# A change to a kernel

A Trainium2 kernel in raw Bass. Each change is traced through the code before it is run; then its result is given, and at the end why.

## The inputs

From the reference program:

~~~python
kernel_name = 'mk_early_fusion_d1_tok_img2048_r4_60660c'
~~~

The reference program's inputs, by name, type and shape:

~~~text
x: float32 [8, 192, 64, 2]
txt: float32 [8, 128, 512]
L0_tok_log_dt: float32 [192]
L0_tok_B_ri: float32 [192, 64, 2]
L0_tok_inv_A_real: float32 [192, 64]
L0_tok_A_imag: float32 [192, 64]
L0_attn_Wq: float32 [512, 512]
L0_attn_Wk: float32 [128, 512]
L0_attn_Wv: float32 [128, 512]
L0_attn_Wo: float32 [512, 512]
L0_attn_bo: float32 [512]
L0_ffn_w_gate: float32 [2048, 512]
L0_ffn_w_up: float32 [2048, 512]
L0_ffn_w_down: float32 [512, 2048]
~~~

## The kernel

This version passes the check below. Parts that the changes do not touch are left out, as marked.

~~~python
import math
from contextlib import ExitStack
import concourse.bass as bass
from concourse import mybir
F32 = mybir.dt.float32
BF16 = mybir.dt.bfloat16
I32 = mybir.dt.int32
ACT = mybir.ActivationFunctionType
ALU = mybir.AluOpType
AX = mybir.AxisListType
NB = 8
NH = 192
NS = 64
L = 512
TXT = 128
SEQ = NH + TXT
ROUND = 1.5 * 2.0 ** 23
TURN = 6.2831850
LN_EPS = 1e-5
class Chain:
    def __init__(self, eng, sem):
        self.eng, self.sem, self.n, self.base = eng, sem, 0, 0
    def __call__(self, ins):
        self.n += 1
        ins.then_inc(self.sem, 1)
        self.eng.wait_ge(self.sem, self.base + self.n)
    def loop(self, start, i, per):
        self.base, self.n = start + i * per, 0
class Mem:
    def __init__(self, nc, phase=""):
        self.nc, self.phase, self.ctx = nc, phase, ExitStack()
    def sb(self, name, shape, dt=F32):
        return self.ctx.enter_context(self.nc.sbuf_tensor(self.phase + name, shape, dt))
    def ps(self, name, shape, dt=F32):
        return self.ctx.enter_context(self.nc.psum_tensor(self.phase + name, shape, dt))
    def sem(self, name):
        return self.ctx.enter_context(self.nc.semaphore(self.phase + name))
def identities(nc, P):
    m = Mem(nc)
    with m.ctx:
        s = m.sem("id_step")
        with nc.Block() as block:
            @block.gpsimd
            def _(pool):
                nc.gpsimd.memset(P["ident"][:], 0.0).then_inc(s, 1)
                pool.wait_ge(s, 1)
                nc.gpsimd.affine_select(out=P["ident"][:], in_=P["ident"][:], compare_op=ALU.not_equal, fill=1.0,
                                        base=0, pattern=[[-1, 128]], channel_multiplier=1).then_inc(s, 1)
                pool.wait_ge(s, 2)
                nc.gpsimd.tensor_copy(P["identb"][:], P["ident"][:]).then_inc(s, 1)
                pool.wait_ge(s, 3)
                nc.gpsimd.memset(P["cst"][:, 0:1], ROUND)
                nc.gpsimd.memset(P["cst"][:, 1:2], -ROUND)
                nc.gpsimd.memset(P["cst"][:, 2:3], math.pi / 2)
def weights_piece(I, n):
    r = n % 4
    if n < 8:
        return I["w_gate" if n < 4 else "w_up"][512 * r:512 * r + 512, :].rearrange("(i p) f -> p i f", p=128)
    return I["w_down"][128 * r:128 * r + 128, :].rearrange("p (i f) -> p i f", i=4)
def ssm_phase(nc, I, P):
    HH, HP = 2, NH // 2
    NA, NBB, NI = 8, 64, 8
    KSTEP = 8
    NK = HP // (2 * KSTEP)
    F = KSTEP * NS
    m = Mem(nc, "ssm_")
    with m.ctx:
# ... lines 68 to 82 left out
        KC = m.sb("KC", [128, HP, NBB])
        KCf = KC[:].rearrange("p h b -> p (h b)")
        xs = KCf[:, 0:12 * 128].rearrange("p (t f) -> p t f", t=12)
        XD = KCf[:, 12 * 128:12 * 384].rearrange("p (t r d n) -> p t r d n", t=12, r=2, d=2)
# ... lines 87 to 90 left out
        GA, GB = t3[:, 1], t3[:, 0]
        g2 = t3[:, 2]
        PK = [m.ps(f"pk{i}", [128, 512]) for i in range(2)]
        CD = m.ps("CD", [128, 2, NB * NH])
        CDf = CD[:].rearrange("p v x -> p (v x)")
        PS = [PK[0][:], PK[1][:]] + [CDf[:, 512 * i:512 * i + 512] for i in range(6)]
# ... lines 97 to 119 left out
        GRE, GIM, QN = ZI, WC, R1
        S = lambda i: sm[:, i, :]
# ... lines 122 to 129 left out
        DVE_TIME_FACTOR = (1, HH - 1, 1)
        LF, UF = 2 * HH, 2 * HH
        def time_factor(eng, h, u, hh, v):
            return eng.tensor_tensor(
                fac[2 + v][:, u, hh, :].rearrange("p (h i j) -> p h i j", h=KSTEP, i=NI),
                tb[:, v, 0, h, :].unsqueeze(3).to_broadcast([128, KSTEP, NI, 8]),
                tb[:, v, 1, h, :].unsqueeze(2).to_broadcast([128, KSTEP, NI, 8]), ALU.mult)
        with nc.Block() as block:
            @block.sync
            def _(sp):
                sp.dma_start(dt[:], I["log_dt"].partition_broadcast(128)).then_inc(ld, 16)
                for q, name in enumerate(("inv_A", "A_imag")):
                    for d in range(2):
                        sp.dma_start(pA[:, q, :, d, :], I[name].rearrange("(k p) n -> p k n", p=HP)).then_inc(ld, 16)
# ... lines 144 to 159 left out
                sp.wait_ge(s_txt, 16)
            @block.gpsimd
            def _(pool):
                for s, step in enumerate((8, 1, 64)):
                    nc.gpsimd.iota(lvi[:, s, :], pattern=[[step, 8]], base=0, channel_multiplier=0).then_inc(s_iota, 1)
                pool.wait_ge(s_tab, 1)
                with pool.Fori(0, NK) as k:
                    for u in range(2):
                        pool.wait_ge(s_k, k * 2 + u + 1)
                        for hh in range(HH):
                            h = bass.ds(k * 2 * KSTEP + u * KSTEP + hh * HP, KSTEP)
                            for v in range(2):
                                if (u, hh, v) != DVE_TIME_FACTOR:
                                    time_factor(nc.gpsimd, h, u, hh, v).then_inc(s_fu, 1)
            @block.vector
            def _(dve):
# ... lines 176 to 260 left out
                def factors(k, u):
                        dve.wait_ge(s_k, k * 2 + u + 1)
                        for hh in range(HH):
                            h = bass.ds(k * 2 * KSTEP + u * KSTEP + hh * HP, KSTEP)
                            for v, G in enumerate((GA, GB)):
                                tt(fac[v][:, u, hh, :].rearrange("p (h c a) -> p h c a", h=KSTEP, c=NB),
                                   CD[:, v, :].rearrange("p (c h) -> p h c", c=NB)[:, h, :].unsqueeze(3).to_broadcast([128, KSTEP, NB, NA]),
                                   G[:, h, :].unsqueeze(2).to_broadcast([128, KSTEP, NB, NA]), ALU.mult).then_inc(s_fl, 1)
                        if u == DVE_TIME_FACTOR[0]:
                            hh, v = DVE_TIME_FACTOR[1:]
                            time_factor(nc.vector, bass.ds(k * 2 * KSTEP + u * KSTEP + hh * HP, KSTEP), u, hh, v).then_inc(s_fl, 1)
# ... lines 272 to 288 left out
            def _(act):
                A = nc.scalar.activation
# ... lines 291 to 297 left out
                act.wait_ge(s_zr, 2)
                for i, step in enumerate((8, 1, 64)):
                    for j in range(8):
                        A(e3[:, i, :, j], S(ZR), ACT.Exp, scale=float(step * j))
                def copy_weights(n):
                    name, r = aw_rows[n]
                    act.wait_ge(s_at, n + 1)
                    dst, src = P[name][:, :, 128 * r:128 * r + 128], PK[n % 2][:].rearrange("p (c x) -> p c x", c=4)
                    if name in ("wqT", "wkT"):
                        dst, src = dst.rearrange("p c (e h) -> p c h e", e=16), src.rearrange("p c (h e) -> p c h e", e=16)
                    A(dst, src, ACT.Copy, scale=0.25 if name == "wqT" else 1.0).then_inc(s_ac, 1)
# ... lines 309 to 316 left out
                def sum_piece(n):
                    act.wait_ge(s_wl[slot(n)], 16 * (n // 4 + 1))
                    if n:
                        act.wait_ge(s_abs, n)
                    A(junk[:], stg[:, 4 * slot(n):4 * slot(n) + 4, :].rearrange("p t l -> p (t l)"), ACT.Abs,
                      accum_out=P["acc"][:, n // 4, n % 4:n % 4 + 1]).then_inc(s_abs, 1)
# ... lines 323 to 336 left out
                def copy_kernel(k, u):
                    act.wait_ge(s_k, k * 2 + u + 3)
                    nc.scalar.copy(KC[:, bass.ds(k * 2 * KSTEP + u * KSTEP, KSTEP), :],
                                   PS[u][:].rearrange("p (h b) -> p h b", h=KSTEP)).then_inc(s_kc, 1)
# ... lines 341 to 352 left out
            def _(pe):
                T = nc.tensor.transpose
# ... lines 355 to 382 left out
                with pe.Fori(0, NK) as k:
                    for u in range(2):
# ... lines 385 to 387 left out
                        for h in range(KSTEP):
                            for q, (a, b) in enumerate(((0, 2), (0, 3), (1, 2), (1, 3))):
                                for hh in range(HH):
                                    ins = nc.tensor.matmul(PK[u][64 * hh:64 * hh + 64, 64 * h:64 * h + 64],
# ... lines 392 to 402 left out
    def __init__(self, m, name, n):
        self.sem, self.n = m.sem(name), n
    def this(self, b, k=None):
        return (b + 1) * self.n + (self.n if k is None else k)
    def last(self, b, k=None):
        return b * self.n + (self.n if k is None else k)
def attention_phase(nc, I, P, h0d, xhd, D_, h1d, out):
    HEADS, KVH, D, GRP = 32, 8, 16, 4
    NP = KVH // 2
    CH = ((0, 128), (128, 128), (256, 64))
    HEAD = 256
    TAIL = SEQ - HEAD
    TERMS = 6
    KR = D * TERMS
    QSTACK = ((0, 48, 0), (48, 80, 1), (80, 96, 2))
    KSTACK = ((0, 48, 0), (48, 80, 0), (80, 96, 0))
    GH = 2 * GRP
    NT = GH * SEQ // 128
    m = Mem(nc, "attention_")
    with m.ctx:
        at = [0]
        def carve(*shape):
            n = math.prod(shape)
            part = P["room"][:, at[0]:at[0] + n]
            at[0] += n
            names = "abc"[:len(shape)]
            return part.rearrange(f"p ({' '.join(names)}) -> p {' '.join(names)}", **dict(zip(names, shape)))
# ... lines 430 to 437 left out
        rr = m.sb("rr", [128, SEQ])
        qs = [m.sb(f"qs{p}", [KR + 2, GH, SEQ], BF16) for p in range(NP)]
        qsf = [q[:].rearrange("k h t -> k (h t)") for q in qs]
        ks = [m.sb(f"ks{i}", [KR + 2, KVH, SEQ], BF16) for i in range(2)]
        mx = [m.sb(f"mx{i}", [128, NT]) for i in range(2)]
        n1 = [m.sb(f"n1_{i}", [NT, 128], BF16) for i in range(2)]
# ... lines 444 to 447 left out
        ST = [m.ps(f"ST{i}", [128, 2, 512]) for i in range(2)]
        R = m.ps("R", [128, 2, 512])
        OA = m.ps("OA", [128, 512])
        PJ = m.ps("PJ", [128, 512])
        MT = OA[0:NT, 384:512]
        PF = [PJ[:], R[:, 0, :], R[:, 1, :], ST[0][:, 0, :]]
        H0, TX, st = P["H0"], P["TX"], P["st"]
        NTI, HID, HALF = NB * SEQ // 128, 2048, 1024
# ... lines 456 to 459 left out
        DOWN = 16
        ROUNDS = {(6, 0, 1): 16, (6, 1, 1): 17, (6, 3, 1): 18, (7, 0, 1): 19, (7, 1, 7): 20, (7, 1, 8): 21, (7, 2, 7): 22, (7, 2, 8): 23}
        QUANTS = {(6, 0, 5): 16, (6, 1, 5): 17, (7, 0, 7): 18, (7, 0, 9): 19, (7, 2, 0): 20, (7, 2, 2): 21, (7, 3, 0): 22, (7, 3, 2): 23}
        LOADS = {(5, 1): (16,), (5, 2): (17,), (6, 2): (18,), (6, 3): (19,), (7, 1): (20, 21), (7, 2): (22, 23)}
        TURNS = {(5, 0): (15,), (7, 0): (16, 17), (7, 1): (18, 19), (7, 2): (20, 21), (7, 3): (22, 23)}
# ... lines 465 to 475 left out
        PG, PU = [[t[:, i, :] for i in range(2)] for t in ST]
        PX = R[:, 0, :].bitcast(BF16).rearrange("p (c t) -> p c t", c=8)
        PH = [t.bitcast(BF16).rearrange("p (c t) -> p c t", c=8) for t in (R[:, 1, :], OA[:])]
        PD = PJ
# ... lines 480 to 488 left out
        GROUPS = (lambda t: t[:, :, 0], lambda t: t[:, 0, 1:], lambda t: t[:, 1:, 1:])
        s_bn = m.sem("moments_chain")
        s_var = m.sem("variances_ready")
        s_mh = m.sem("exponents_set")
        s_ve = m.sem("variances_offset")
        s_rs = m.sem("rstd_ready")
        s_nb = m.sem("offsets_ready")
        s_nr = m.sem("rows_normalised")
# ... lines 497 to 503 left out
        C = lambda name, n: Count(m, name, n)
# ... lines 505 to 542 left out
        def tiles(eng, tile):
            with eng.Fori(0, (NTI - 4) // 2) as i:
                for u in range(2):
                    tile(i * 2 + 2 + u, i + 1, u, lambda d: True)
            for t in range(NTI - 2, NTI + 2):
                tile(t, t // 2, t % 2, lambda d: 0 <= t + d < NTI)
        def first(tile, t, *between):
            tile(t, t // 2, t % 2, lambda d: 0 <= t + d < NTI, *between)
        def wait(eng, c, value):
            eng.wait_ge(c.sem, value)
        def batches(eng, step):
            step(0, 0, lambda d: 0 <= d < NB, 0)
            with eng.Fori(0, (NB - 4) // 2) as i:
                for u in range(2):
                    step(i * 2 + 1 + u, 1 - u, lambda d: True, None)
            for b in range(NB - 3, NB):
                step(b, b % 2, lambda d: 0 <= b + d < NB, b)
        def wait_moved(eng, c, b, p, before=0):
            wait(eng, c[p % 2], c[p % 2].this(b, 16 * (p // 2 + 1 - before)))
        def group(b, par, p, d):
            k = (p + d) // NP
            return b + k, (par + k) % 2, (p + d) % NP, k
        with nc.Block() as block:
            @block.sync
            def _(sp):
                def load_x(b):
                    bb = bass.ds(b, 1)
                    wait(sp, c_xp, c_xp.last(b))
                    for part, t0, tn in ((0, 0, 128), (1, NH, 128), (2, 128, TAIL)):
                        sp.dma_start(xb[0:tn, part, :], xhd[bb, t0:t0 + tn, :].rearrange("o p l -> (o p) l")).then_inc(c_x.sem, 16)
                def load_residual(b, par):
                    bb = bass.ds(b, 1)
                    wait(sp, c_hs, c_hs.last(b))
                    sp.dma_start(ho[:, 0, :], h0d[bb, 0:128, :].rearrange("o p l -> (o p) l")).then_inc(c_r.sem, 16)
                    sp.dma_start(ho[:, 1, :], I["txt"][bb, :, :].rearrange("o p l -> (o p) l")).then_inc(c_r.sem, 16)
                    if par == 0:
                        wait(sp, c_hsm, c_hsm.last(b))
                    sp.dma_start(ho[64 * par:64 * par + TAIL, 2, :], h0d[bb, 128:NH, :].rearrange("o p l -> (o p) l")).then_inc(c_rm.sem, 16)
                def store_tails(b):
                    wait(sp, c_hm, c_hm.this(b))
                    for k in range(2):
                        sp.dma_start(h1d[bass.ds((b - 1 + k) * SEQ + 128, TAIL), :], ho[64 * k:64 * k + TAIL, 2, :]).then_inc(c_hsm.sem, 16)
                def store_h1(b):
                    for k in range(2):
                        wait(sp, c_h1, c_h1.this(b, k + 1))
                        sp.dma_start(h1d[bass.ds(b * SEQ + NH * k, 128), :], ho[:, k, :]).then_inc(c_hs.sem, 16)
                def store_parts(b, n):
                    wait(sp, c_q3, c_q3.this(b, n + 1))
                    if n == 0:
                        wait(sp, c_kl, c_kl.last(b))
                    else:
                        wait(sp, c_ql[n - 1], c_ql[n - 1].last(b))
                    sp.dma_start(D_["parts"][n].rearrange("s x t -> x s t"), qp[:, n, :, :]).then_inc(c_qd[n].sem, 16)
                def load_queries(b, p):
                    wait(sp, c_s, c_s.last(b, 10 * p + 10))
                    wait(sp, c_qd[p + 1], c_qd[p + 1].this(b))
                    src = D_["parts"][p + 1].rearrange("s (e h) t -> s e (h t)", e=D)
                    for r0, r1, part in QSTACK:
                        for k in range(r0, r1, D):
                            sp.dma_start(qsf[p][k:k + D, :], src[part]).then_inc(c_ql[p].sem, 16)
                def load_keys(b, par):
                    wait(sp, c_s, c_s.last(b, 0))
                    wait(sp, c_qd[0], c_qd[0].this(b))
                    src = D_["parts"][0].rearrange("s (e g) t -> (s e) (g t)", e=D)
                    for r0, r1, x0 in KSTACK:
                        sp.dma_start(ks[par][r0:r1].rearrange("k g t -> k (g t)"), src[x0:x0 + r1 - r0, :]).then_inc(c_kl.sem, 16)
                def load_shifts(b, p):
                    wait(sp, c_nm, c_nm.this(b, 2 * p + 2))
                    for n, part in enumerate((n1, n2)):
                        if n:
                            wait(sp, c_an, c_an.last(b, p + 1))
                        sp.dma_start(qsf[p][KR + n:KR + n + 1, :].rearrange("o (t x) -> o t x", x=128), part[p % 2][:]).then_inc(c_sh[p].sem, 16)
                def store_outputs(b, p):
                    wait(sp, c_oe, c_oe.this(b, 2 * p + 2))
                    wait_moved(sp, c_ol, b, p, 2)
                    wait_moved(sp, c_ul, b, p, 2)
                    sp.dma_start(D_["outs"][p].rearrange("g x t -> x g t"), os_[p % 2][:]).then_inc(c_os[p % 2].sem, 16)
                def load_outputs(b, par, p, last):
                    if last:
                        wait(sp, c_an, c_an.this(b, p - 1))
                    wait_moved(sp, c_os, b, p)
                    src = D_["outs"][p].rearrange("g (j r) t -> g j r t", j=GRP)
                    sp.dma_start(sn[p % 2], src[:, :, D:2 * D, :]).then_inc(c_ul[p % 2].sem, 16)
                    sp.dma_start(aT[par][:, p, :], src[:, :, 0:D, :]).then_inc(c_ol[p % 2].sem, 16)
                def half_at(n):
                    if n < DOWN:
                        return n // 4 % 2, n // 8 * 2 + n % 4 // 2, n % 2
                    return 2, (n - DOWN) // 2, n % 2
                def load_half(n):
                    if n >= 2:
                        sp.wait_ge(s_wq, n - 1)
                    k, r, h = half_at(n)
                    if n < DOWN:
                        src = I["w_up" if k else "w_gate"][512 * r + 256 * h:512 * r + 256 * h + 256, :].rearrange("(i p) f -> p i f", p=128)
                        sp.dma_start(wst[h].rearrange("p (i f) -> p i f", i=2), src).then_inc(s_wl[h], 16)
                    else:
                        sp.dma_start(wst[h], I["w_down"][128 * r:128 * r + 128, HALF * h:HALF * h + HALF]).then_inc(s_wl[h], 16)
                def turn_half(n):
                    k, r, h = half_at(n)
                    sp.wait_ge(s_wq, n + 1)
                    if n == DOWN:
                        wait(sp, c_pj, c_pj.this(NB - 1))
                    dst = P["uT" if k else "gT"][:, r, 8 * h:8 * h + 8, :] if n < DOWN else dT[h][:, :, 128 * r:128 * r + 128]
                    sp.dma_start(dst, wqb[h], transpose=True).then_inc(s_wt[h], 16)
                def load_rows(t, par):
                    sp.dma_start(ha[par], h1d[bass.ds(t * 128, 128), :]).then_inc(ca[par].sem, 16)
                def tile(t, half, par, has):
                    if has(2):
                        wait(sp, c_xq, c_xq.this(t))
                        load_rows(t + 2, par)
                    if has(-2):
                        wait(sp, c_o, c_o.this(t - 2))
                    if has(0):
                        sp.dma_start(hf[par], h1d[bass.ds(t * 128, 128), :]).then_inc(cf[par].sem, 16)
                    if has(-2):
                        sp.dma_start(out[bass.ds((t - 2) * 128, 128), :], oo[par]).then_inc(co[par].sem, 16)
# ... lines 659 to 735 left out
            def _(pe):
                mm = nc.tensor.matmul
                def rows(b, par, p, i):
                    if i == 0:
                        wait(pe, c_ql[p], c_ql[p].this(b))
                        if p == 0:
                            wait(pe, c_kl, c_kl.this(b))
                    for k in range(2):
                        t = 2 * i + k
                        wait(pe, c_mr, c_mr.this(b, NT * p + t - 1))
                        mm(R[:, k, 0:SEQ], qsf[p][0:KR, 128 * t:128 * t + 128], ks[par][0:KR, 2 * p + t // 10, :], start=True, stop=True).then_inc(c_m.sem, 1)
                def transpose_maxima(b, p):
                    wait(pe, c_mr, c_mr.this(b, NT * p + NT))
                    wait(pe, c_oe, c_oe.this(b, 2 * p - 4))
                    nc.tensor.transpose(MT, mx[p % 2][:], P["ident"][:]).then_inc(c_mt.sem, 1)
                def scores(b, par, p, unit):
# ... lines 752 to 756 left out
                    for h in range(2):
                        for gp in ((kind // 2,) if kind < 4 else (0, 1)):
                            g = 2 * p + gp
                            c0, cn = CH[kind % 2] if kind < 4 else CH[2]
                            o = ST[n % 2][:, h, 0:SEQ] if kind < 4 else ST[n % 2][64 * gp:64 * gp + 64, h, 0:SEQ]
                            ins = mm(o, ks[par][:, g, c0:c0 + cn], qs[p][:, GRP * gp + 2 * u + h, :], start=True, stop=True)
                    ins.then_inc(c_s.sem, 1)
                def weighted(b, par, p, gp, ch, behind_shifts):
# ... lines 765 to 781 left out
                def transpose_x(b, c, has_before):
                    if c == 0:
                        wait(pe, c_x, c_x.this(b))
                        if has_before:
                            wait(pe, c_h1, c_h1.this(b - 3))
                    else:
                        wait(pe, c_xT, c_xT.this(b, c))
                    for s, (t0, tn) in enumerate(CH):
                        ins = nc.tensor.transpose(PJ[:, t0:t0 + tn], xb[0:tn, s, 128 * c:128 * c + 128], P["ident"][0:tn, 0:tn])
                    ins.then_inc(c_xp.sem, 1)
                def transpose_first(c):
                    if c == 0:
                        wait(pe, c_x, c_x.this(0))
                    for part, (t0, tn) in enumerate(((0, 96), (96, 96), (NH, 128))):
                        ins = nc.tensor.transpose(PF[c][:, t0:t0 + tn], xb[0:tn, part, 128 * c:128 * c + 128], P["ident"][0:tn, 0:tn])
                    ins.then_inc(c_xp.sem, 1)
# ... lines 798 to 816 left out
                def values(b, i):
                    if i == 0:
                        wait(pe, c_r1, c_r1.this(b, 3))
                    for c in range(4):
                        ins = mm(PJ[:, 128 * i:128 * i + 128], xT[:, c, 128 * i:128 * i + 128], P["wvT"][:, c, :], start=(c == 0), stop=(c == 3))
                    if i == 2:
                        ins.then_inc(c_vp.sem, 1)
# ... lines 824 to 844 left out
                def step(b, par, has, known):
                    for p in range(NP):
# ... lines 847 to 849 left out
                        W = lambda gp, ch: has(kw) and weighted(bw, parw, pw, gp, ch, has(km))
                        T = lambda c: has(1) and transpose_x(b + 1, c, has(-1))
                        Q = lambda n, c: has(1) and project(b + 1, n, c, par, has(-1))
                        V = lambda i: has(1) and values(b + 1, i)
                        O = lambda s, c: has(-1) and project_out(b - 1, 1 - par, s, c, has(1))
                        X = lambda: has(km) and transpose_maxima(bm, pm)
# ... lines 856 to 940 left out
                def gate_up(t, par, n):
                    wait(pe, c_mu, c_mu.this(t, n - 1) if n >= 2 else c_mu.last(t, n + 3))
                    for ps, w in ((PG, "gT"), (PU, "uT")):
                        for c in range(4):
                            ins = mm(ps[n % 2], xqT[par][:, c, :], P[w][:, n, c::4, :], start=(c == 0), stop=(c == 3))
                    ins.then_inc(c_gu.sem, 1)
                def transpose_hidden(t, par, h):
                    wait(pe, c_ht2, c_ht2.this(t, h + 1))
                    wait(pe, c_hc[h], c_hc[h].last(t))
                    for c in range(8):
                        k = 8 * h + c
                        ins = nc.tensor.transpose(PH[h][:, c, :], hq[par][:, 128 * k:128 * k + 128], P["identb"][:])
                    ins.then_inc(c_htp.sem, 1)
                def down(t, par, h):
                    wait(pe, c_hc[h], c_hc[h].this(t))
                    if h == 0:
                        wait(pe, c_o, c_o.this(t - 1))
                    for k in range(8):
                        ins = mm(PD[:], hqT[par][:, 8 * h + k, :], dT[h][:, k, :], start=(h == 0 and k == 0), stop=(h == 1 and k == 7))
                    if h == 1:
                        ins.then_inc(c_dn.sem, 1)
                def transpose_rows(t, par):
                    wait(pe, c_xq, c_xq.this(t))
                    wait(pe, c_xe, c_xe.this(t - 1))
                    for c in range(4):
                        ins = nc.tensor.transpose(PX[:, c, :], xq[par][:, 128 * c:128 * c + 128], P["identb"][:])
                    ins.then_inc(c_xt.sem, 1)
# ... lines 968 to 991 left out
                def project_tile(k):
                    for c in range(4):
                        project_out(NB - 1, 1, k, c, False)
# ... lines 995 to 998 left out
                    pe.wait_ge(q, 16 + 16 * 8)
                first(tile, -1)
                first(tile, 0)
                first(tile, 1, project_tile)
                tiles(pe, tile)
            @block.scalar
            def _(act):
                def copy_x(b, c, first=False):
                    wait(act, c_xp, c_xp.this(b, c + 1))
                    if first:
                        nc.scalar.copy(xT[:, c, 0:128], PF[c][:, 0:128])
                        nc.scalar.copy(xT[:, c, 128:HEAD], PF[c][:, NH:SEQ])
                        tail = PF[c][:, 128:NH]
                    else:
                        nc.scalar.copy(xT[:, c, 0:HEAD], PJ[:, 0:HEAD])
                        tail = PJ[:, HEAD:SEQ]
                    nc.scalar.copy(xT[:, c, HEAD:].rearrange("p (k t) -> p k t", k=2),
                                   tail.unsqueeze(1).to_broadcast([128, 2, TAIL])).then_inc(c_xT.sem, 1)
                def part1(b, n):
                    wait(act, c_qd[n], c_qd[n].last(b))
                    wait(act, c_pj, c_pj.this(b, n + 1))
                    nc.scalar.copy(qp[:, n, 0, :], PJ[:, 0:SEQ]).then_inc(c_q1.sem, 1)
                def part2(b, n):
                    wait(act, c_r1, c_r1.this(b, n + 1))
                    nc.scalar.copy(qp[:, n, 1, :], rr[:]).then_inc(c_q2.sem, 1)
                def values(b, par):
                    wait(act, c_vp, c_vp.this(b))
                    nc.scalar.copy(vt[par][:, :, :, 0:16], PJ[:, 0:384].rearrange("p (s g d) -> p s g d", s=3, g=KVH)).then_inc(c_v.sem, 1)
                def copy_outputs(b, p, gp):
                    if gp == 0:
                        wait_moved(act, c_os, b, p, 1)
                    wait(act, c_av, c_av.this(b, 2 * p + gp + 1))
                    nc.scalar.copy(os_[p % 2][:, gp, :], OA[:, 0:SEQ]).then_inc(c_oe.sem, 1)
                def step(b, par, has, known):
                    for p in range(NP):
                        bw, parw, pw, kw = group(b, par, p, -1)
                        O = lambda gp: has(kw) and copy_outputs(bw, pw, gp)
                        T = lambda c: has(1) and copy_x(b + 1, c)
                        A1 = lambda n: has(1) and part1(b + 1, n)
                        A2 = lambda n: has(1) and part2(b + 1, n)
                        for unit in range(10):
                            n = 10 * p + unit
                            if has(0):
                                if unit == 0:
                                    wait(act, c_av, c_av.last(b, 6 + 2 * p) if p < 2 else c_av.this(b, 2 * (p - 1)))
                                wait(act, c_s, c_s.this(b, n + 1))
                                nc.scalar.activation(pr[p % 2][:, unit // 2, 2 * (unit % 2):2 * (unit % 2) + 2, :],
                                                     ST[n % 2][:, :, 0:SEQ], ACT.Exp).then_inc(c_e.sem, 1)
                            if p == 0:
                                if unit == 2:
                                    O(0)
                                if unit < 4:
                                    T(unit)
                                if unit == 5:
                                    A1(0)
                                elif unit == 6:
                                    A2(0), O(1)
                                elif unit == 8:
                                    A1(1)
                                elif unit == 9:
                                    A2(1)
                            elif p < 3:
                                if unit == 2:
                                    O(0)
                                elif unit == 4:
                                    A1(p + 1)
                                elif unit == 5:
                                    A2(p + 1)
                                elif unit == 6:
                                    O(1)
                                elif unit == 9 and p == 1 and has(1):
                                    values(b + 1, 1 - par)
                            else:
                                if unit == 2:
                                    O(0)
                                elif unit == 3:
                                    A1(4)
                                elif unit == 4:
                                    A2(4)
                                elif unit == 5:
                                    O(1)
                            if known is None and unit == 1:
                                round_half(b * 4 + p - 4, p % 2, 1 - par)
                            elif (known, p, unit) in ROUNDS:
                                n = ROUNDS[known, p, unit]
                                round_half(n, n % 2, 2)
                def round_half(n, h, w):
                    act.wait_ge(s_wl[h], 16 * ((n - h) // 2 + 1) if w == 2 else n * 8 + 16 - 8 * h)
                    nc.scalar.activation(wst[h], wst[h], ACT.Identity, scale=P["inv"][:, w:w + 1], bias=P["cst"][:, 0:1]).then_inc(s_wr, 1)
                def normalise_text(c):
                    nc.scalar.activation(TX[:, c, :], TX[:, c, :], ACT.Identity, scale=rs[:, c:c + 1], bias=nb[:, c:c + 1]).then_inc(s_nr, 1)
                def normalise_rows(c):
                    for k in range(2):
                        n = NB * (k + 1) + c
                        nc.scalar.activation(H0[:, NB * k + c, :], H0[:, NB * k + c, :], ACT.Identity,
                                             scale=rs[0:96, n:n + 1], bias=nb[0:96, n:n + 1]).then_inc(s_nr, 1)
                    act.wait_ge(s_nr, NB - 1 + 2 * c)
                    act.dma_start(xhd[c, 0:NH, :].rearrange("(k p) l -> p k l", p=96),
                                  H0.rearrange("p (k c) l -> p k c l", c=NB)[:, :, c, :]).then_inc(s_x1 if c == 1 else s_xo, 16)
                for v in vt:
                    nc.scalar.activation(v[:, :, :, 16:32], P["ident"][:, 0:1].unsqueeze(2).unsqueeze(3).to_broadcast([128, 3, KVH, 16]),
                                         ACT.Copy, scale=0.0, bias=1.0)
                act.wait_ge(s_tot, 1)
                nc.scalar.activation(P["acc"][:, 0, 0:1], P["cst"][:, 2:3], ACT.Exp)
                for c in range(4):
                    copy_x(0, c, True)
                for n in range(2):
                    part1(0, n)
                    part2(0, n)
                act.wait_ge(s_nb, 1)
                for c in range(1, 4):
                    normalise_text(c)
                part1(0, 2)
                part2(0, 2)
                values(0, 0)
                for c in range(4, NB):
                    normalise_text(c)
                act.wait_ge(s_nr, 7)
                act.dma_start(xhd[1:, NH:, :].rearrange("c p l -> p c l"), TX[:, 1:, :]).then_inc(s_x1, 16)
                act.wait_ge(s_nb, 2)
                act.wait_ge(s_ho, 32)
                normalise_rows(1)
                normalise_rows(2)
                part1(0, 3)
                part2(0, 3)
                normalise_rows(3)
                normalise_rows(4)
                normalise_rows(5)
                part1(0, 4)
                part2(0, 4)
                normalise_rows(6)
                normalise_rows(7)
                act.wait_ge(s_inv, 1)
                act.wait_ge(s_x1, 32)
                act.wait_ge(s_xo, 16 * (NB - 2))
                batches(act, step)
                for gp in range(2):
                    copy_outputs(NB - 1, 3, gp)
                nc.scalar.activation(P["acc"][:, 0, 0:1], P["cst"][:, 2:3], ACT.Silu)
                A = nc.scalar.activation
                def round_hidden(t, par, k):
                    h = slice(1024 * (k // 2), 1024 * (k // 2) + 1024)
                    if k % 2 == 0:
                        if k == 0:
                            wait(act, c_ih, c_ih.this(t))
                        A(hid[par][:, h], hid[par][:, h], ACT.Identity, scale=sc[par][:, IH:IH + 1], bias=P["cst"][:, 0:1]).then_inc(c_ht1.sem, 1)
                    else:
                        wait(act, c_ht1, c_ht1.this(t, k // 2 + 1))
                        A(hq[par][:, h], hid[par][:, h], ACT.Identity, bias=P["cst"][:, 1:2]).then_inc(c_ht2.sem, 1)
                def copy_hidden(t, par, h):
                    wait(act, c_htp, c_htp.this(t, h + 1))
                    nc.scalar.copy(hqT[par][:, 8 * h:8 * h + 8, :], PH[h]).then_inc(c_hc[h].sem, 1)
                def tile(t, half, par, has):
                    if has(-2):
                        copy_hidden(t - 2, par, 1)
                    for n in range(4):
                        if has(-1):
                            if n == 3:
                                copy_hidden(t - 1, 1 - par, 0)
                            for k in ((0,), (1, 2), (3,), ())[n]:
                                round_hidden(t - 1, 1 - par, k)
                        if has(0):
                            wait(act, c_gu, c_gu.this(t, n + 1))
                            A(sg[n % 2], PG[n % 2], ACT.Silu, scale=sc[par][:, SXG:SXG + 1]).then_inc(c_si.sem, 1)
                act.wait_ge(s_wq, 24)
                first(tile, 0)
                first(tile, 1)
                tiles(act, tile)
            @block.gpsimd
            def _(pool):
                tt = nc.gpsimd.tensor_tensor
                def part3(b, n):
                    wait(pool, c_q2, c_q2.this(b, n + 1))
                    tt(qp[:, n, 2, :], rr[:], qp[:, n, 1, :], ALU.subtract).then_inc(c_q3.sem, 1)
                def normalise(b, par, p):
                    wait_moved(pool, c_ol, b, p)
                    wait(pool, c_rc, c_rc.this(b, p + 1))
                    if par == 0 and p == 0:
                        wait(pool, c_wm, c_wm.last(b))
                    tt(aT[par][:, p, 0:HEAD], aT[par][:, p, 0:HEAD], sn[p % 2][:, 0:HEAD], ALU.mult)
                    tt(tl[:, p, TAIL * par:TAIL * par + TAIL], aT[par][:, p, HEAD:], sn[p % 2][:, HEAD:], ALU.mult).then_inc(c_an.sem, 1)
                def step(b, par, has, known):
                    for p in range(NP):
                        bo, paro, po, ko = group(b, par, p, -2)
                        if has(1):
                            part3(b + 1, p + 1 if p else 0)
                        if p == 0 and has(1):
                            part3(b + 1, 1)
                        if has(ko):
                            normalise(bo, paro, po)
                def rstd(g):
                    pool.wait_ge(s_var, g + 1)
                    v, r = GROUPS[g](mvg[:, :, :, 1]), GROUPS[g](rsg)
                    nc.gpsimd.tensor_scalar(r, v, LN_EPS, None, ALU.add).then_inc(s_ve, 1)
                    pool.wait_ge(s_ve, g + 1)
                    tt(r, r, GROUPS[g](mh[:].rearrange("p (g c) -> p g c", c=NB)), ALU.pow).then_inc(s_rs, 1)
                nc.gpsimd.memset(mh[:], -0.5).then_inc(s_mh, 1)
                pool.wait_ge(s_mh, 1)
                rstd(0)
                rstd(1)
                part3(0, 0)
                part3(0, 1)
                part3(0, 2)
                rstd(2)
                part3(0, 3)
                part3(0, 4)
                batches(pool, step)
                def tile(t, half, par, has):
                    if has(2):
                        s = lambda k: sc[par][:, k:k + 1]
                        wait(pool, ca[par], ca[par].this(half + 1))
                        tt(ha[par], ha[par], bias, ALU.add).then_inc(c_ab.sem, 1)
                    if has(0):
                        wait(pool, cf[par], cf[par].this(half))
                        tt(hf[par], hf[par], bias, ALU.add).then_inc(c_fb.sem, 1)
                    if has(2):
                        wait(pool, c_ag, c_ag.this(t + 2))
                        tt(s(VE), s(VAR), s(VE), ALU.add).then_inc(c_ve.sem, 1)
                        wait(pool, c_ve, c_ve.this(t + 2))
                        tt(s(RS), s(VE), mh[:, 0:1], ALU.pow).then_inc(c_rs.sem, 1)
                        tt(hc[par], ha[par], s(MEAN).to_broadcast([128, L]), ALU.subtract).then_inc(c_ce.sem, 1)
                pool.wait_ge(s_bo, 16)
                first(tile, -2)
                normalise(NB - 1, 1, 2)
                first(tile, -1)
                normalise(NB - 1, 1, 3)
                first(tile, 0)
                first(tile, 1)
                tiles(pool, tile)
            @block.vector
            def _(dve):
                tt = nc.vector.tensor_tensor
                def rest1(b, n):
                    wait(dve, c_q1, c_q1.this(b, n + 1))
                    wait(dve, c_q3, c_q3.this(b, n))
                    tt(rr[:], PJ[:, 0:SEQ], qp[:, n, 0, :], ALU.subtract).then_inc(c_r1.sem, 1)
                def maximum(b, p, i):
                    if i == 0:
                        wait(dve, c_mt, c_mt.this(b, p - 1) if p >= 2 else c_mt.last(b, p + 3))
                    for t in range(2 * i, 2 * i + 2):
                        wait(dve, c_m, c_m.this(b, NT * p + t + 1))
                        nc.vector.reduce_max(mx[p % 2][:, t:t + 1], R[:, t % 2, 0:SEQ], axis=AX.X).then_inc(c_mr.sem, 1)
                def shifts(b, p):
                    wait(dve, c_mt, c_mt.this(b, p + 1))
                    wait(dve, c_sh[(p - 2) % NP], c_sh[(p - 2) % NP].this(b) if p >= 2 else c_sh[p + 2].last(b))
                    a, c = n1[p % 2], n2[p % 2]
                    nc.vector.tensor_scalar(a[:], MT, -1.0, None, ALU.mult).then_inc(c_nm.sem, 1)
                    wait(dve, c_nm, c_nm.this(b, 2 * p + 1))
                    nc.vector.scalar_tensor_tensor(c[:], MT, -1.0, a[:], ALU.mult, ALU.subtract).then_inc(c_nm.sem, 1)
                def invert(b, p, k):
                    if k == 0:
                        wait_moved(dve, c_ul, b, p)
                    part = sn[p % 2][:, 80 * k:80 * k + 80]
                    ins = nc.vector.reciprocal(part, part)
                    if k == 3:
                        ins.then_inc(c_rc.sem, 1)
                def add_residual(b, k):
                    if k == 0:
                        wait(dve, c_r, c_r.this(b))
                    wait(dve, c_wo, c_wo.this(b, k + 1))
                    tt(ho[:, k, :], PJ[:], ho[:, k, :], ALU.add).then_inc(c_h1.sem, 1)
                def add_tails(b):
                    wait(dve, c_rm, c_rm.this(b))
                    wait(dve, c_wm, c_wm.this(b))
                    tt(ho[:, 2, :], PJ[:], ho[:, 2, :], ALU.add).then_inc(c_hm.sem, 2)
                def step(b, par, has, known):
                    for p in range(NP):
                        br, parr, pr_, kr = group(b, par, p, 2)
                        bm, parm, pm, km = group(b, par, p, 1)
                        bo, paro, po, ko = group(b, par, p, -2)
                        for unit in range(10):
                            if has(kr):
                                maximum(br, pr_, unit)
                            if known is None and unit == 5:
                                quantise_half(b * 4 + p - 4, p % 2)
                            elif (known, p, unit) in QUANTS:
                                n = QUANTS[known, p, unit]
                                quantise_half(n, n % 2)
                            if unit == 0 and has(km):
                                shifts(bm, pm)
                            if has(1) and (p, unit) in ((0, 6), (1, 5), (2, 5), (3, 4)):
                                rest1(b + 1, (0, 2, 3, 4)[p])
                            if unit >= 6 and has(ko):
                                invert(bo, po, unit - 6)
                            if p == 0 and unit == 9 and has(1):
                                rest1(b + 1, 1)
                            if p == 3 and unit == 7 and has(-1) and par == 0:
                                add_residual(b - 1, 0)
                        if p == 2 and has(-1):
                            add_residual(b - 1, 0) if par else add_tails(b - 1)
                        if p == 3 and has(-1):
                            add_residual(b - 1, 1)
                def quantise_half(n, h):
                    dve.wait_ge(s_wr, n + 1)
                    dve.wait_ge(s_wt[h], n * 8 + 16 - 8 * h)
                    nc.vector.tensor_scalar(wqb[h], wst[h], ROUND, 1.0, ALU.subtract, ALU.min).then_inc(s_wc, 1)
                    dve.wait_ge(s_wc, n + 1)
                    nc.vector.tensor_scalar(wqb[h], wqb[h], -1.0, None, ALU.max).then_inc(s_wq, 1)
                def moments(t):
                    nc.vector.bn_stats(st[0:96, t, :], H0[:, t - NB, :]).then_inc(s_bn, 1)
                def aggregate(ts):
                    for t in ts:
                        pt = 128 if t < NB else 96
                        ins = nc.vector.bn_aggr(mv[0:pt, t, :], st[0:pt, t, :])
                    ins.then_inc(s_var, 1)
                def offsets(g):
                    dve.wait_ge(s_rs, g + 1)
                    nc.vector.scalar_tensor_tensor(GROUPS[g](nbg), GROUPS[g](mvg[:, :, :, 0]), -1.0, GROUPS[g](rsg), ALU.mult, ALU.mult).then_inc(s_nb, 1)
                nc.vector.memset(mv[:], 1.0).then_inc(s_bn, 1)
                nc.vector.memset(ones[:], 1.0)
                nc.vector.reduce_sum(tot[:], P["acc"][:], axis=AX.X).then_inc(s_tot, 1)
                moments(NB)
                moments(2 * NB)
                dve.wait_ge(s_bn, 3)
                aggregate((0, NB, 2 * NB))
                aggregate(range(1, NB))
                dve.wait_ge(s_pm, 1)
                nc.vector.tensor_scalar(P["ws"][:], OA[:, 0:3], 1.0 / (2048 * 512), LN_EPS, ALU.mult, ALU.add).then_inc(s_ws, 1)
                dve.wait_ge(s_ws, 1)
                nc.vector.reciprocal(P["inv"][:], P["ws"][:]).then_inc(s_inv, 1)
                dve.wait_ge(s_rs, 1)
                for k in range(3):
                    t = (NB, 2 * NB, 0)[k]
                    pt = 96 if t else 128
                    src = H0[:, t - NB, :] if t else TX[:, 0, :]
                    ins = nc.vector.tensor_scalar(xb[0:pt, k, :], src, mv[0:pt, t, 0:1], rs[0:pt, t:t + 1], ALU.subtract, ALU.mult)
                ins.then_inc(c_x.sem, 48)
                offsets(1)
                rest = [NB * (k + 1) + c for c in range(1, NB) for k in range(2)]
                for t in rest[:4]:
                    moments(t)
                for k in ks:
                    nc.vector.memset(k[KR:KR + 2, :, :], 1.0)
                rest1(0, 0)
                for t in rest[4:7]:
                    moments(t)
                rest1(0, 1)
                for t in rest[7:10]:
                    moments(t)
                rest1(0, 2)
                for t in rest[10:]:
                    moments(t)
                dve.wait_ge(s_bn, 17)
                aggregate(rest)
                offsets(2)
                for p in range(2):
                    for unit in range(10):
                        maximum(0, p, unit)
                        if p == 1 and unit == 0:
                            shifts(0, 0)
                        if unit == 4:
                            rest1(0, 3 + p)
                batches(dve, step)
                ts, stn = nc.vector.tensor_scalar, nc.vector.scalar_tensor_tensor
                def row_moments(t, par):
                    wait(dve, c_ab, c_ab.this(t))
                    nc.vector.bn_stats(stt[par][:], ha[par]).then_inc(c_ch.sem, 1)
                    wait(dve, c_ch, c_ch.this(t, 1))
                    nc.vector.memset(sc[par][:, VE:VE + 1], LN_EPS)
                    nc.vector.bn_aggr(sc[par][:, MEAN:VAR + 1], stt[par][:]).then_inc(c_ag.sem, 1)
                def row_scale(t, par):
                    s = lambda k: sc[par][:, k:k + 1]
                    def link(ins, k):
                        ins.then_inc(c_ch.sem, 1)
                        wait(dve, c_ch, c_ch.this(t, k))
                    wait(dve, c_ce, c_ce.this(t))
                    link(nc.vector.tensor_reduce(s(AM), hc[par], axis=AX.X, op=ALU.max, apply_absolute_value=True), 2)
                    wait(dve, c_rs, c_rs.this(t))
                    link(ts(s(SX), s(AM), s(RS), 1.0 / 127.0, ALU.mult, ALU.mult), 3)
                    link(ts(s(SX), s(SX), LN_EPS, None, ALU.add), 4)
                    link(nc.vector.reciprocal(s(IX), s(SX)), 5)
                    link(tt(s(IX), s(IX), s(RS), ALU.mult), 6)
                def round_rows(t, par):
                    s = lambda k: sc[par][:, k:k + 1]
                    tt(s(SXG), s(SX), P["ws"][:, 0:1], ALU.mult)
                    tt(s(SXU), s(SX), P["ws"][:, 1:2], ALU.mult)
                    ts(hc[par], hc[par], s(IX), ROUND, ALU.mult, ALU.add).then_inc(c_ch.sem, 1)
                    wait(dve, c_ch, c_ch.this(t, 7))
                    ts(xq[par], hc[par], ROUND, 127.0, ALU.subtract, ALU.min).then_inc(c_xq.sem, 1)
                def tile(t, half, par, has, between=lambda n: None):
                    s = lambda k: sc[par][:, k:k + 1]
                    for n in range(4):
                        if has(1) and n == 3:
                            wait(dve, c_xt, c_xt.this(t + 1))
                            ts(xqT[1 - par], PX[:, 0:4, :], -128.0, None, ALU.max).then_inc(c_xe.sem, 1)
                        if has(0):
                            wait(dve, c_si, c_si.this(t, n + 1))
                            stn(hid[par][:, 512 * n:512 * n + 512], PU[n % 2], s(SXU), sg[n % 2], ALU.mult, ALU.mult).then_inc(c_mu.sem, 1)
                        if has(1) and n == 0:
                            row_scale(t + 1, 1 - par)
                        if has(1) and n == 1:
                            round_rows(t + 1, 1 - par)
                        if has(-2) and n == 1:
                            wait(dve, c_dn, c_dn.this(t - 2))
                            wait(dve, c_fb, c_fb.this(t - 2))
                            wait(dve, co[par], co[par].last(half - 1))
                            stn(oo[par], PD[:], s(SHD), hf[par], ALU.mult, ALU.add).then_inc(c_o.sem, 1)
                        between(n)
                    if has(0):
                        wait(dve, c_mu, c_mu.this(t))
                        nc.vector.tensor_reduce(s(AM2), hid[par], axis=AX.X, op=ALU.max, apply_absolute_value=True).then_inc(c_hch.sem, 1)
                        wait(dve, c_hch, c_hch.this(t, 1))
                        ts(s(SH), s(AM2), 1.0 / 127.0, LN_EPS, ALU.mult, ALU.add).then_inc(c_hch.sem, 1)
                        wait(dve, c_hch, c_hch.this(t, 2))
                        nc.vector.reciprocal(s(IH), s(SH)).then_inc(c_ih.sem, 1)
                        tt(s(SHD), s(SH), P["ws"][:, 2:3], ALU.mult)
                    if has(2):
                        row_moments(t + 2, par)
                def invert_all(p):
                    for k in range(4):
                        invert(NB - 1, p, k)
                def add_tile(n):
                    if n == 0:
                        add_tails(NB - 1)
                    elif n < 3:
                        add_residual(NB - 1, n - 1)
                first(tile, -2)
                first(tile, -1, lambda n: n == 2 and invert_all(2))
                first(tile, 0, lambda n: n == 2 and invert_all(3))
                first(tile, 1, add_tile)
                tiles(dve, tile)
def program(nc, I, out):
    P = {}
    h0d = nc.dram_tensor("h0_scratch", (NB, NH, L), F32, kind="Internal").ap()
    xhd = nc.dram_tensor("xh_scratch", (NB, SEQ, L), F32, kind="Internal").ap()
    h1d = nc.dram_tensor("h1_scratch", (NB * SEQ, L), F32, kind="Internal").ap()
    D_ = {"parts": [nc.dram_tensor(f"parts_scratch{n}", (3, 128, SEQ), BF16, kind="Internal").ap() for n in range(5)],
          "outs": [nc.dram_tensor(f"outs_scratch{p}", (2, 128, SEQ), F32, kind="Internal").ap() for p in range(4)]}
    m = Mem(nc)
    with m.ctx:
        P["ident"] = m.sb("ident", [128, 128])
        P["identb"] = m.sb("identb", [128, 128], BF16)
        P["cst"] = m.sb("cst", [128, 3])
        P["ws"] = m.sb("ws", [128, 3])
        P["inv"] = m.sb("inv", [128, 3])
        P["acc"] = m.sb("acc", [128, 3, 4])
        P["st"] = m.sb("st", [128, 24, 6])
        P["room"] = m.sb("room", [128, (16 + NB) * L])
        P["H0"] = P["room"][0:96, 0:16 * L].rearrange("p (t l) -> p t l", l=L)
        P["TX"] = P["room"][:, 16 * L:].rearrange("p (t l) -> p t l", l=L)
        for name, n in (("wqT", 512), ("wkT", 128), ("wvT", 128), ("woT", 512)):
            P[name] = m.sb(name, [128, 4, n])
        identities(nc, P)
        ssm_phase(nc, I, P)
        P["gT"] = m.sb("gT", [128, 4, 16, 128], BF16)
        P["uT"] = m.sb("uT", [128, 4, 16, 128], BF16)
        attention_phase(nc, I, P, h0d, xhd, D_, h1d, out.rearrange("b s l -> (b s) l"))
NAMES = {"x": "x", "txt": "txt", "L0_tok_log_dt": "log_dt", "L0_tok_B_ri": "B_ri", "L0_tok_inv_A_real": "inv_A",
         "L0_tok_A_imag": "A_imag", "L0_attn_Wq": "Wq", "L0_attn_Wk": "Wk", "L0_attn_Wv": "Wv", "L0_attn_Wo": "Wo",
         "L0_attn_bo": "bo", "L0_ffn_w_gate": "w_gate", "L0_ffn_w_up": "w_up", "L0_ffn_w_down": "w_down"}
def kernel(**inputs):
    import numpy as _np
    import concourse.bacc as _bacc
    from concourse import mybir as _mybir
    from concourse.bass_utils import run_bass_kernel_spmd as _run
    nc = _bacc.Bacc("TRN2", target_bir_lowering=False, num_devices=1)
    arrays, args = {}, {}
    for name, short in NAMES.items():
        a = _np.ascontiguousarray(inputs[name])
        arrays[f"in_{name}_dram"] = a
        args[short] = nc.dram_tensor(f"in_{name}_dram", a.shape, _mybir.dt.from_np(a.dtype), kind="ExternalInput").ap()
    o = nc.dram_tensor("out_0_dram", (NB, SEQ, L), _mybir.dt.float32, kind="ExternalOutput").ap()
    program(nc, args, o)
    r = _run(nc, [arrays], core_ids=[0])
    return r.results[0]["out_0_dram"]
~~~

## The check

Each version is built for the chip and then run in the instruction-level simulator with its race detector on. The run must end, and the outputs must be finite and agree with the reference within bounds. A version can fail by a data race, a semaphore race, a deadlock, NaN or inf, wrong values, a read of memory that it has not written, or a refusal by the build. The simulator fills memory that was never written with NaN and refuses most reads of bytes that still belong to an earlier tile.

## Change 1, to the kernel above

~~~diff
--- before.py
+++ after.py
@@ -1196,6 +1196,10 @@
                 pool.wait_ge(s_mh, 1)
                 rstd(0)
                 rstd(1)
+                pool.wait_ge(s_rs, 2)
+                for i, k in enumerate(ks):
+                    nc.gpsimd.memset(k[KR:KR + 2, :, :], 1.0).then_inc(s_mh, 1)
+                    pool.wait_ge(s_mh, i + 2)
                 part3(0, 0)
                 part3(0, 1)
                 part3(0, 2)
@@ -1327,8 +1331,6 @@
                 rest = [NB * (k + 1) + c for c in range(1, NB) for k in range(2)]
                 for t in rest[:4]:
                     moments(t)
-                for k in ks:
-                    nc.vector.memset(k[KR:KR + 2, :, :], 1.0)
                 rest1(0, 0)
                 for t in rest[4:7]:
                     moments(t)
~~~

### Trace

1. Hunks in order.
 - Hunk 1 (`pool` prologue, after `rstd(1)`): adds `pool.wait_ge(s_rs, 2)`, then for `i` = 0, 1 a `nc.gpsimd.memset(k[KR:KR + 2, :, :], 1.0)` on `ks[i]` (SBUF, BF16, partitions 96 and 97, 8 x 320 elements) with `.then_inc(s_mh, 1)` and `pool.wait_ge(s_mh, i + 2)`.
 - Hunk 2 (`dve` prologue): removes the two Vector memsets of the same rows, which carried no increment.

2. Names and operands. `ks` is the list built in `attention_phase` with shape `[KR + 2, KVH, SEQ]` = [98, 8, 320]. `KR` = 16 * 6 = 96, so the slice 96:98 is inside the tensor. The loop variables `i` and `k` are locals of the pool body; `part3`, `normalise`, `step` and `rstd` take their own arguments, so nothing is shadowed. The destination is SBUF, which GpSimd can reach, and the kernel already issues `nc.gpsimd.memset(mh[:], -0.5)`. Partition start 96 is a quadrant start, with no PSUM involved.

3. Can `pool.wait_ge(s_rs, 2)` be met? `rstd(0)` and `rstd(1)` each end in `tt(... ALU.pow).then_inc(s_rs, 1)`, giving 1 and 2. They wait on `s_var` 1 and 2, raised by the two `aggregate` calls on `dve`, both issued before `dve.wait_ge(s_pm, 1)` and `dve.wait_ge(s_rs, 1)`. The third increment of `s_rs` comes from `rstd(2)`, later in the same pool stream. Therefore the value is exactly 2 here and no cycle forms. `offsets(1)` needs `s_rs` >= 2, `offsets(2)` needs 3; the counts are unchanged.

4. `s_mh` by value. The `mh` memset makes 1, and `pool.wait_ge(s_mh, 1)` takes it. Memset of `ks[0]` makes 2, awaited as 0 + 2; memset of `ks[1]` makes 3, awaited as 1 + 2. Each increment is issued only after the previous value was awaited, so a given value has a single source. No other printed line waits on or clears `s_mh`; the whole vector and scalar blocks are printed.

5. Do the removed lines leave a count short? They incremented nothing. `s_bn` is 1 (mv memset) + 2 (first moments) + 14 (`rest`) = 17, matching `dve.wait_ge(s_bn, 17)`. `rest1(0, 0)` now follows `moments(t)` directly; it touches `rr`, `PJ` and `qp`, with its own waits.

6. Who reads rows 96:98 of `ks`? `rows` reads only `ks[par][0:KR, ...]`. `scores` reads `ks[par][:, g, c0:c0+cn]`, all 98 rows, on the PE. Formerly the ordering came through increments of `dve` after the memset. Is there now a path from the pool memsets to the PE?
 - After `pool.wait_ge(s_mh, 3)` the pool issues `part3(0, 0)`, whose `tt` raises `c_q3`. The memsets have completed by then, since engine-attached increments fire on completion.
 - `store_parts(b, 0)` on SP waits `c_q3.this(b, 1)` and its DMA raises `c_qd[0]`.
 - `load_keys` waits `c_qd[0].this(b)` and its DMAs raise `c_kl`.
 - `rows(..., i == 0, p == 0)` on the PE waits `c_kl.this(b)`.
 So batch 0 scores follow the memset of `ks[0]`. The head of `scores` and the PE prologue calls are left out in part; scores of batch 0 need the keys that `c_kl` announces. `ks[1]`, used first for batch 1, was filled before the same `c_q3` increment and lies further behind.

7. Could the count be satisfied without `part3`? `this(0, 1)` is n + 1, so the counters appear to start raised by n in left-out lines. Assuming that, the value n + 1 still needs the first real increment. A second path exists: `rest1(0, 1)` waits `c_q3.this(0, 1)`, and PE `values` waits `c_r1.this(b, 3)`.

8. Conflicting writes? `load_keys` writes `r0:r1` up to row 96 only, disjoint from 96 and 97. `load_shifts` writes rows 96 and 97 of `qsf[p]`, a different tensor. The memset comes earlier than before, yet inside the attention Block, after the SSM phase has left its own. Batches never rewrite these rows, so the ones persist.

9. Neighbours on pool. The Trainium skill's GPSIMD page warns that consecutive Pool instructions are not a barrier between cores; here each memset is awaited, and `part3` reads `rr` and `qp`, not `ks`. `rstd(2)` reads `mh`, settled long before. Contention with Vector for the shared port costs time only.

10. Does the delay stall anything for good? `part3(0, 0)` waits `c_q2`, raised by the scalar engine after `rest1`; neither of these steps for `part3(0, 0)` waits on the memsets, and `c_q3` still arrives.

11. Weighing. The riskiest access is the PE read of rows 96:98 in `scores`, now without the Vector-side order; `wait(pe, c_kl, c_kl.this(b))` behind `c_q3` closes it. No fault was met, and the forecast is a pass.

Verdict before the run: it passes the check (chance of passing: 94 in 100).

### Result

The version passed the check. It also gave the right result on a Trainium2 chip.

## Why change 1 passed

A near version failed with a data race:

~~~text
RaceCondition: Serialization hazard (Pool instruction with Q7 core 6 writing SBUF partitions 96-111 then Pool instruction with Q7 core 0 writing SBUF partitions 96-111): the earlier instruction is Pool instruction #62 and engine Pool is only synchronized with Pool instructions through #61 when the current instruction issues; two Q7 cores both reading, or both writing, the same 16 SBUF partitions at the same time can corrupt data and hang the Pool engine (seen on trn2 hardware). Make the Pool engine wait for the earlier instruction's completion before it issues the current one.
Earlier instruction:
[cut]
~~~

From that version to this one:

~~~diff
--- before.py
+++ after.py
@@ -1197,6 +1197,8 @@
                 rstd(0)
                 rstd(1)
-                for k in ks:
-                    nc.gpsimd.memset(k[KR:KR + 2, :, :], 1.0)
+                pool.wait_ge(s_rs, 2)
+                for i, k in enumerate(ks):
+                    nc.gpsimd.memset(k[KR:KR + 2, :, :], 1.0).then_inc(s_mh, 1)
+                    pool.wait_ge(s_mh, i + 2)
                 part3(0, 0)
                 part3(0, 1)
~~~

The riskiest place is the entry to the first memset. `k[KR:KR + 2, :, :]` starts at partition 96, and in a Pool compute instruction the Q7 cores are counted from the operand's start partition, so core 0 writes partitions 96 and 97. In an instruction that starts at partition 0, core 6 serves 96-111. The message states the deciding rule: two Q7 cores both reading, or both writing, the same 16 partitions need a completion wait between them, or data can be corrupted and the Pool engine hang.

The near version issued the memsets straight after `rstd(1)` with no wait. The last instruction of `rstd(1)` is `tt(r, r, ..., ALU.pow).then_inc(s_rs, 1)`, while `pool.wait_ge(s_ve, g + 1)` covers only the add before it. That fits "synchronized ... only through #61" with #62 outstanding. The message's listing is cut, but its order, core 6 and then core 0, puts the memset second, since the memsets are the only printed Pool instructions whose operand starts at 96; so the pair is this `pow` and the first memset.

`pool.wait_ge(s_rs, 2)` waits for that `pow`. On the exit side, `pool.wait_ge(s_mh, i + 2)` holds the next Pool work, `part3(0, 0)`, until the memset has finished; a version without only that wait was not run. In the kernel before the change the memsets ran on Vector, so no such Pool pair existed. This version also gave the right result on the chip.

The trace in hindsight. The forecast was right. Step 11 put the greatest risk at the PE read and not at the entry to the first memset, where the near version failed. Step 9 came closest: it raised the core barrier and noted that each memset is awaited, but it tested shared data ("not `ks`"), whereas the hazard concerns shared partitions whatever the tensor. Step 3 treated `pool.wait_ge(s_rs, 2)` only as a wait that must be met, and did not see that it separates `rstd(1)` from the memset. Step 6 closed the other real risk, the PE read, through `c_q3`, `c_qd[0]` and `c_kl`. Steps 6 and 7 leaned on left-out lines: the head of `scores`, and a guess about how the counters start. The pass settles for the simulator that this order suffices.

To carry over. When a Pool instruction whose operand starts at a non-zero partition is placed among Pool instructions that start at 0, map the Q7 cores from each start partition and check for a completion wait on both sides wherever different cores meet in the same 16 partitions, even if the tensors differ.
